# Q/K three-way bf16 split in the attention phase: double-buffered part tiles, with the middle rounding moved from the Pool engine to the Scalar engine

A Trainium2 kernel in raw Bass, reviewed for correctness before it was run.

## The reference

~~~python
import numpy as np
import jax
import jax.numpy as jnp
def _softmax(x, axis=-1):
    return jax.nn.softmax(x, axis=axis)
def _gelu(x):
    return jax.nn.gelu(x, approximate=True)
def _silu(x):
    return jax.nn.silu(x)
def _sigmoid(x):
    return jax.nn.sigmoid(x)
def _layernorm(x, axis=-1, eps=1e-05):
    m = jnp.mean(x, axis=axis, keepdims=True)
    v = jnp.var(x, axis=axis, keepdims=True)
    return (x - m) / jnp.sqrt(v + eps)
def _scatter_add(tgt, idx, src, axis=0):
    return tgt.at[idx].add(src)
def _segment_sum(src, seg, n):
    return jax.ops.segment_sum(src, seg, n)
kernel_name = 'mk_macaron_d1_jaxref_r8_251d3d'
def setup_inputs(seed: int=0):
    np.random.seed(seed)
    _w = jnp.asarray
    def _L0_attn_setup():
        import jax, jax.numpy as jnp
        import numpy as np
        B, T, C, H = (2, 256, 128, 16)
        R = 32
        LORA_SCALE = 0.5
        HD = C // H
        def lora_linear(x, w, b, la, lb):
            return x @ w.T + b + LORA_SCALE * (x @ la.T @ lb.T)
        key = jax.random.key(seed)
        ks = jax.random.split(key, 8)
        std = 0.02
        return {'x': jax.random.normal(ks[0], (B, T, C), jnp.float32), 'w_attn': jax.random.normal(ks[1], (3 * C, C), jnp.float32) * std, 'b_attn': jnp.zeros((3 * C,), jnp.float32), 'la_attn': jax.random.normal(ks[2], (R, C), jnp.float32) * std, 'lb_attn': jax.random.normal(ks[3], (3 * C, R), jnp.float32) * std, 'w_proj': jax.random.normal(ks[4], (C, C), jnp.float32) * std, 'b_proj': jnp.zeros((C,), jnp.float32), 'la_proj': jax.random.normal(ks[5], (R, C), jnp.float32) * std, 'lb_proj': jax.random.normal(ks[6], (C, R), jnp.float32) * std}
    _L0_attn_in = _L0_attn_setup()
    def _L0_ffn_setup():
        import jax, jax.numpy as jnp
        import numpy as np
        NUM_EXPERTS = 8
        IN_FEATURES = 128
        HIDDEN_FEATURES = 512
        GATE_DIM = 16
        EPS = 0.0001
        key = jax.random.key(seed)
        ks = jax.random.split(key, 7)
        hidden_states = jax.random.normal(ks[0], (1, 256, IN_FEATURES), dtype=jnp.float32)
        wg_red = jax.random.normal(ks[1], (GATE_DIM, IN_FEATURES), dtype=jnp.float32) * 0.02
        wg = jax.random.normal(ks[2], (NUM_EXPERTS, GATE_DIM), dtype=jnp.float32)
        w1 = jax.random.uniform(ks[3], (NUM_EXPERTS, IN_FEATURES, HIDDEN_FEATURES), dtype=jnp.float32)
        b1 = jax.random.uniform(ks[4], (NUM_EXPERTS, HIDDEN_FEATURES), dtype=jnp.float32)
        w2 = jax.random.uniform(ks[5], (NUM_EXPERTS, HIDDEN_FEATURES, IN_FEATURES), dtype=jnp.float32)
        b2 = jax.random.uniform(ks[6], (NUM_EXPERTS, IN_FEATURES), dtype=jnp.float32)
        return {'hidden_states': hidden_states, 'wg_red': wg_red, 'wg': wg, 'w1': w1, 'b1': b1, 'w2': w2, 'b2': b2}
    _L0_ffn_in = _L0_ffn_setup()
    _d = {'L0_attn_x': _L0_attn_in['x'], 'L0_attn_w_attn': _L0_attn_in['w_attn'], 'L0_attn_b_attn': _L0_attn_in['b_attn'], 'L0_attn_la_attn': _L0_attn_in['la_attn'], 'L0_attn_lb_attn': _L0_attn_in['lb_attn'], 'L0_attn_w_proj': _L0_attn_in['w_proj'], 'L0_attn_b_proj': _L0_attn_in['b_proj'], 'L0_attn_la_proj': _L0_attn_in['la_proj'], 'L0_attn_lb_proj': _L0_attn_in['lb_proj'], 'L0_ffn_wg_red': _L0_ffn_in['wg_red'], 'L0_ffn_wg': _L0_ffn_in['wg'], 'L0_ffn_w1': _L0_ffn_in['w1'], 'L0_ffn_b1': _L0_ffn_in['b1'], 'L0_ffn_w2': _L0_ffn_in['w2'], 'L0_ffn_b2': _L0_ffn_in['b2']}
    _x0 = _d['L0_attn_x']
    _d['L0_attn_x'] = jax.random.normal(jax.random.fold_in(jax.random.key(seed), 1), (4, 1024, 128), dtype=_x0.dtype)
    del _x0
    return _d
def reference(L0_attn_x, L0_attn_w_attn, L0_attn_b_attn, L0_attn_la_attn, L0_attn_lb_attn, L0_attn_w_proj, L0_attn_b_proj, L0_attn_la_proj, L0_attn_lb_proj, L0_ffn_wg_red, L0_ffn_wg, L0_ffn_w1, L0_ffn_b1, L0_ffn_w2, L0_ffn_b2):
    def _L0_attn_ref(x, w_attn, b_attn, la_attn, lb_attn, w_proj, b_proj, la_proj, lb_proj):
        import jax, jax.numpy as jnp
        import numpy as np
        B, T, C, H = (2, 256, 128, 16)
        R = 32
        LORA_SCALE = 0.5
        HD = C // H
        def lora_linear(x, w, b, la, lb):
            return x @ w.T + b + LORA_SCALE * (x @ la.T @ lb.T)
        Bsz, Tlen, Cdim = x.shape
        qkv = lora_linear(x, w_attn, b_attn, la_attn, lb_attn)
        q, k, v = jnp.split(qkv, 3, axis=2)
        rs = lambda t: t.reshape(Bsz, Tlen, H, HD).transpose(0, 2, 1, 3)
        q, k, v = (rs(q), rs(k), rs(v))
        att = jnp.einsum('bhqd,bhkd->bhqk', q, k) * (1.0 / np.sqrt(HD))
        causal = jnp.tril(jnp.ones((Tlen, Tlen), dtype=bool))
        att = jnp.where(causal[None, None], att, -jnp.inf)
        att = jax.nn.softmax(att, axis=-1)
        y = jnp.einsum('bhqk,bhkd->bhqd', att, v)
        y = y.transpose(0, 2, 1, 3).reshape(Bsz, Tlen, Cdim)
        return lora_linear(y, w_proj, b_proj, la_proj, lb_proj)
    def _L0_ffn_ref(hidden_states, wg_red, wg, w1, b1, w2, b2):
        import jax, jax.numpy as jnp
        import numpy as np
        NUM_EXPERTS = 8
        IN_FEATURES = 128
        HIDDEN_FEATURES = 512
        GATE_DIM = 16
        EPS = 0.0001
        b, t, c = hidden_states.shape
        x = hidden_states.reshape(-1, c)
        xr = x @ wg_red.T
        wg_unit = wg / jnp.maximum(jnp.linalg.norm(wg, axis=1, keepdims=True), EPS)
        logits = xr @ wg_unit.T
        gates = jax.nn.softmax(logits, axis=1)
        indices_s = jnp.argmax(gates, axis=1)
        scores = jnp.max(gates, axis=1)
        E = wg.shape[0]
        out = jnp.zeros_like(x)
        for e in range(E):
            mask = (indices_s == e).astype(x.dtype)[:, None]
            h = jax.nn.gelu(x @ w1[e] + b1[e], approximate=False)
            out = out + mask * (h @ w2[e] + b2[e])
        out = out * scores[:, None]
        return out.reshape(b, t, c)
    x = L0_attn_x
    x = x + 0.5 * _L0_ffn_ref(_layernorm(x, axis=-1), L0_ffn_wg_red, L0_ffn_wg, L0_ffn_w1, L0_ffn_b1, L0_ffn_w2, L0_ffn_b2)
    x = x + _L0_attn_ref(_layernorm(x, axis=-1), L0_attn_w_attn, L0_attn_b_attn, L0_attn_la_attn, L0_attn_lb_attn, L0_attn_w_proj, L0_attn_b_proj, L0_attn_la_proj, L0_attn_lb_proj)
    x = x + 0.5 * _L0_ffn_ref(_layernorm(x, axis=-1), L0_ffn_wg_red, L0_ffn_wg, L0_ffn_w1, L0_ffn_b1, L0_ffn_w2, L0_ffn_b2)
    return x
_drawn_inputs = setup_inputs
def setup_inputs(seed=0):
    import zlib
    import numpy as np
    out = dict(_drawn_inputs(seed))
    spreads = {'L0_attn_b_attn': (0.0, 0.8), 'L0_attn_b_proj': (0.0, 1.657)}
    factors = {'L0_attn_w_attn': 8.0,
     'L0_attn_la_attn': 8.0,
     'L0_attn_lb_attn': 8.0,
     'L0_attn_w_proj': 8.0,
     'L0_attn_la_proj': 8.0,
     'L0_attn_lb_proj': 8.0,
     'L0_ffn_b1': 4.024,
     'L0_ffn_b2': 22.454}
    for name, (base, spread) in spreads.items():
        noise = np.random.default_rng([zlib.crc32(name.encode()), seed]).standard_normal(out[name].shape)
        drawn = base * np.exp(spread * noise) if base else spread * noise
        out[name] = jnp.asarray(drawn.astype(out[name].dtype))
    for name, factor in factors.items():
        out[name] = (out[name] * factor).astype(out[name].dtype)
    return out
~~~

## The kernel before

This version passed the check below.

Parts that the change does not touch are left out, as marked.

~~~python
from contextlib import ExitStack
import concourse.bass as bass
from concourse import mybir
P = 128
ALU = mybir.AluOpType
ACT = mybir.ActivationFunctionType
F32 = mybir.dt.float32
BF16 = mybir.dt.bfloat16
I32 = mybir.dt.int32
U32 = mybir.dt.uint32
AX_X = mybir.AxisListType.X
LN_EPS = 1e-5
NORM_EPS = 1e-4
LORA_SCALE = 0.5
BRANCH = 0.5
STAGE = 3
LOWEST = -3.0e38
HEADS = 16
G4 = 4
DMA = 16
Q_PARTS = (0, 0, 0, 1, 1, 1, 2)
K_PARTS = (0, 1, 2, 0, 1, 2, 0)
STACK_RUNS = 3
def macaron_kernel(nc, x, w_attn, b_attn, la_attn, lb_attn, w_proj, b_proj, la_proj, lb_proj,
                   wg_red, wg, w1, b1, w2, b2, out):
    B, T, C = x.shape
    N = B * T
    NT = N // P
    NG = NT // G4
    E, _, F = w1.shape
    FK = F // P
    GD = wg.shape[1]
    R = la_attn.shape[0]
    NS = NT + E - 1
    HD = C // HEADS
    SCALE = float(HD) ** -0.5
    QUADS = HEADS // 4
    QT = T // P
    CW = 512
    NCH = T // CW
    DIAG = CW // P
    SR = len(Q_PARTS) * HD
    KR = SR + 3
    STEPS = [(c, j) for c in range(NCH) for j in range(DIAG * (c + 1))]
    NSTEP = len(STEPS)
    CHUNKS = [(i, kc, pr, hh) for i in range(QT) for kc in range(i // DIAG + 1) for pr in range(2) for hh in range(2)]
    NP1 = len(CHUNKS)
    MAX_PER = NP1 // NSTEP
    MAX_LEAD = 6
    MAX_ITEMS = NP1 + 1
    NQ = B * QUADS
    PRING = 3
    assert C == P and NP1 % NSTEP == 0 and NSTEP % PRING == 0 and NT % 8 == 0
    assert NP1 % (N // CW - NCH) == 0 and MAX_PER == 4 and MAX_LEAD % 2 == 0 and DIAG % 2 == 0
    def diag(t):
        c, j = STEPS[t]
        return j >= DIAG * c
    def width(t):
        c, j = STEPS[t]
        return CW - P * max(0, j - DIAG * c)
    NDIAG = sum(diag(t) for t in range(NSTEP))
    with ExitStack() as ctx:
        def sb(name, shape, dt):
            return ctx.enter_context(nc.sbuf_tensor(name, shape, dt))
        def sem(name):
            return ctx.enter_context(nc.semaphore(name))
        def dram(name, shape, dt):
            return nc.dram_tensor(name, shape, dt, kind="Internal").ap()
        ps = ctx.enter_context(nc.psum_tensor("ps", [P, 8, 512], F32))
# ... lines 70 to 87 left out
        starts = sb("starts", [1, NS], F32)
        stats = sb("stats", [P, NT, 6], F32)
        lnw = sb("lnw", [P, 6, NT], F32)
        mean = sb("mean", [P, NT], F32)
        rstd = sb("rstd", [P, NT], F32)
        logit = sb("logit", [P, NT, E], F32)
        gtmp = sb("gtmp", [P, NT, E], F32)
        slot_of = sb("slot_of", [P, NT, E], F32)
        gexp = sb("gexp", [P, NT, E], F32)
        gmax = sb("gmax", [P, 3, NT], F32)
        score = sb("score", [P, NT], F32)
        onehot = sb("onehot", [P, NT, E], BF16)
        scanA = sb("scanA", [P, NT // 2 + NT, E], F32)
        scanB = sb("scanB", [P, NT // 2 + NT, E], F32)
        cnt_i = sb("cnt_i", [P, 2, E], I32)
        padA = sb("padA", [P, E // 2 + E], F32)
        padB = sb("padB", [P, E // 2 + E], F32)
        ebase = sb("ebase", [P, E], F32)
        pos_f = sb("pos_f", [P, NT], F32)
        pos = sb("pos", [P, NT], I32)
        ecmp = sb("ecmp", [1, NS, E - 1], F32)
        etab_f = sb("etab_f", [1, NS], F32)
        etab = sb("etab", [1, NS], I32)
        AW = 2 * (4 * 2 * T // 2) + 4 * QT * P + PRING * 4 * CW
        arena = sb("arena", [P, AW], F32)
        def carve(at, words):
            assert at + words <= AW
            return arena[:, at:at + words], at + words
        gath, at = carve(0, NT * C)
        xin, at = carve(at, 4 * C)
        xs, at = carve(at, 2 * P)
        hid, at = carve(at, 2 * F)
        hT, at = carve(at, 2 * F)
        yr, at = carve(at, 4 * C)
        gath = gath.rearrange("p (a c) -> p a c", a=NT)
        xin = xin.rearrange("p (r c) -> p r c", r=4)
        xs = xs.rearrange("p (r c) -> p r c", r=2)
        hid = hid.rearrange("p (r c) -> p r c", r=2)
        hT = hT.rearrange("p (r k c) -> p r k c", r=2, k=FK)
        yr = yr.rearrange("p (r c) -> p r c", r=4)
        q_stk, at = carve(0, 4 * 2 * T // 2)
        k_stk, at = carve(at, 4 * 2 * T // 2)
        v_aug, at = carve(at, 4 * QT * P)
        prob, _ = carve(at, PRING * 4 * CW)
        vf, at = carve(at, 2 * CW)
        rf, at = carve(at, 2 * CW)
        parts, at = carve(at, 3 * CW)
        q_stk = q_stk.bitcast(BF16).rearrange("p (s r t) -> p s r t", s=4, r=2)
        k_stk = k_stk.bitcast(BF16).rearrange("p (s r t) -> p s r t", s=4, r=2)
        v_aug = v_aug.rearrange("p (s j h d) -> p s j h d", s=4, j=QT, h=4)
        prob = prob.rearrange("p (s g h n) -> p s g h n", s=PRING, g=2, h=2)
        vf = vf.rearrange("p (r n) -> p r n", r=2)
        rf = rf.rearrange("p (r n) -> p r n", r=2)
        parts = parts.bitcast(BF16).rearrange("p (r s n) -> p r s n", r=2, s=3)
        v_all = sb("v_all", [P, NT, C], F32)
        yraw = sb("yraw", [P, NCH, CW], F32)
        rden = sb("rden", [P, NCH, DIAG, 4], F32)
        junk = sb("junk", [P, 2, 512], BF16)
        mx = sb("mx", [P, 2, 4, QT], F32)
        mx0 = sb("mx0", [P, 4, QT], F32)
        nm = sb("nm", [4 * QT, 3, P], F32)
        nm_parts = sb("nm_parts", [4 * QT, 3, P], BF16)
        wattn_in, at = carve(at, 3 * C)
        la_in, at = carve(at, C)
        lb_in, at = carve(at, 3 * R)
        wproj_in, at = carve(at, C)
        lap_in, at = carve(at, C)
        lbp_in, at = carve(at, R)
        lbT, at = carve(at, 4 * C)
        wattn_in = wattn_in.rearrange("p (j c) -> p j c", j=3)
        lb_in = lb_in.rearrange("p (j r) -> p j r", j=3)
        la_in, lap_in, lbT = la_in[0:R], lap_in[0:R], lbT[0:R]
        wgred_in = sb("wgred_in", [GD, C], F32)
        wg_in = sb("wg_in", [E, GD], F32)
        wg_sq = sb("wg_sq", [E, GD], F32)
        wg_n = sb("wg_n", [E, 3], F32)
        wg_unit = sb("wg_unit", [E, GD], F32)
        wgT = sb("wgT", [GD, E], F32)
        BF_W = E * (F + C) // P
# ... lines 167 to 172 left out
        stack_d = dram("stack_d", [2, HEADS, SR, N], BF16)
        nm_d = dram("nm_d", [3, 4 * QT, P], BF16)
        x_dram = x.rearrange("b t c -> (b t) c").rearrange("(a p) c -> p a c", p=P)
        out_dram = out.rearrange("b t c -> (b t) c").rearrange("(a p) c -> p a c", p=P)
        BW1 = E * F // P
        block = ctx.enter_context(nc.Block())
        TILE_STEPS = NS + 3
        FIRST = 8
        LAST = FIRST + 4 * ((NS - FIRST) // 4)
        def tile_steps(eng, step):
            for s in range(FIRST):
                step(s, s % 4, s // 4)
            with eng.Fori(FIRST // 4, LAST // 4) as turn:
                for r in range(4):
                    step(turn * 4 + r, r, turn)
# ... lines 188 to 193 left out
        def per_ring(r):
            return (NS - r + 3) // 4
        x_in = [sem(f"x_in{g}") for g in range(4)]
        w1_in, w2_in, small_in, gate_in, bias_i, bias_out, bias_back = (
            sem(n) for n in ("w1_in", "w2_in", "small_in", "gate_in", "bias_i", "bias_out", "bias_back"))
        consts, zeros_done, slots_clear = sem("consts"), sem("zeros_done"), sem("slots_clear")
        CONSTS = 16
        bn_done, etab_done, root_in, root_done = sem("bn_done"), sem("etab_done"), sem("root_in"), sem("root_done")
        dve = sem("dve")
        wprep_pe, wprep_got = sem("wprep_pe"), sem("wprep_got")
        bias_split = sem("bias_split")
        z_ready, zt_put, zt_got = sem("z_ready"), sem("zt_put"), sem("zt_got")
        logits_done, gate_sub, gate_exp, onehot_done, counted, pos_done = (
            sem(n) for n in ("logits_done", "gate_sub", "gate_exp", "onehot_done", "counted", "pos_done"))
        scattered = sem("scattered")
        slot_in = [sem(f"slot_in{r}") for r in range(4)]
        xt_put, xt_got, up_done, gelu_done, ht_put, ht_got, down_done, y_got = (
            sem(n) for n in ("xt_put", "xt_got", "up_done", "gelu_done", "ht_put", "ht_got", "down_done", "y_got"))
        y_out = [sem(f"y_out{r}") for r in range(4)]
        gathered = [sem(f"gathered{g}") for g in range(4)]
        moe_added, out_done = sem("moe_added"), sem("out_done")
        SMALL_LOADS = 9
        wt_put, wt_got = sem("wt_put"), sem("wt_got")
        qk_put, v32_got, hi_got, rest_got, mid_got, parts_done = (
            sem(n) for n in ("qk_put", "v32_got", "hi_got", "rest_got", "mid_got", "parts_done"))
        qk_out = [sem("q_out"), sem("k_out")]
        v_mul, v_got, k_ones, v_ones = sem("v_mul"), sem("v_got"), sem("k_ones"), sem("v_ones")
        stack_in = [sem(f"stack_in{s}") for s in range(4)]
        quad_free, vaug_in = sem("quad_free"), sem("vaug_in")
        max_mul, max_free, max_done = sem("max_mul"), sem("max_free"), sem("max_done")
        nm_pool, nm_done, nm_out, nm_in = sem("nm_pool"), sem("nm_done"), sem("nm_out"), sem("nm_in")
        score_mul = [sem("score_mulA"), sem("score_mulB")]
        exp_done = [sem("exp_doneA"), sem("exp_doneB")]
        causal_done, prob_free, sums_got, turned, rden_done = (
            sem(n) for n in ("causal_done", "prob_free", "sums_got", "turned", "rden_done"))
        pv_free = [sem(f"pv_free{c}") for c in range(NCH)]
        y_ready, yt_put, yt_got, proj_mul, proj_sum, att_added = (
            sem(n) for n in ("y_ready", "yt_put", "yt_got", "proj_mul", "proj_sum", "att_added"))
        passed, passed_pool = sem("passed"), sem("passed_pool")
        OUT_RUN = STACK_RUNS * DMA
        NQK = N // CW
        def quads(eng, quad):
            with eng.Fori(0, B - 1) as b:
                for r in range(QUADS):
                    quad(b, r, b * QUADS + r)
            for r in range(QUADS):
                quad(B - 1, r, (B - 1) * QUADS + r)
        BATCH_STEPS = QUADS * NSTEP
        def score_steps(eng, step, head, tail):
            def at(b, g):
                q, t = divmod(g, NSTEP)
                step(b, q, b * QUADS + q, t)
            for g in range(head):
                at(0, g)
            with eng.Fori(0, B - 1) as b:
                for g in range(head, head + BATCH_STEPS):
                    at(b, g)
            for g in range(head, BATCH_STEPS + tail):
                at(B - 1, g)
        def real(u):
            return not isinstance(u, int) or 0 <= u < NQ
        def max_chunks(t):
            n = MAX_PER * (t + MAX_LEAD)
            ahead, n = (1, n) if n < NP1 else (2, n - NP1)
            return ahead, range(n, n + MAX_PER)
        def first(u):
            return isinstance(u, int) and u == 0
        def chunk_item(u, n):
            return n if first(u) else u * MAX_ITEMS + (n - 1 + (n >= MAX_PER))
        def turn_item(u):
            return (u + 1) * MAX_ITEMS + (MAX_PER - 1 if real(u + 1) else -1)
        def chunk_bank(u, r, n):
            return 5 + (n if first(u) else r * MAX_ITEMS + n - 1 + (n >= MAX_PER)) % 2
        def turn_bank(u, r):
            return 5 + ((r + 1) * MAX_ITEMS + (MAX_PER if real(u + 1) else 0) - 1) % 2
        PV_BANK = (4, 7)
        def attention_sp(sp):
            rows = stack_d.rearrange("w h (d k) n -> w (h d) k n", d=HD)
            def store(n):
                for w in range(2):
                    sp.wait_ge(parts_done, n * 2 + (w + 1))
                    cols = slice(n * CW, (n + 1) * CW)
                    for k0, blocks, src in (((0, 3, parts[:, w, 0:1, :].broadcast_to([P, 3, CW])),
                                             (3, 3, parts[:, w, 1:2, :].broadcast_to([P, 3, CW])),
                                             (6, 1, parts[:, w, 2:3, :])),
                                            ((0, 3, parts[:, w, :, :]), (3, 3, parts[:, w, :, :]), (6, 1, parts[:, w, 0:1, :])))[w]:
                        sp.dma_start(rows[w, :, k0:k0 + blocks, cols], src).then_inc(qk_out[w], DMA)
            def load_stack(b, r, u):
                sp.wait_ge(quad_free, u + 1)
                for w, stk in ((0, q_stk), (1, k_stk)):
                    for half in range(2):
                        src = stack_d[w, 4 * r + half:4 * r + half + 3:2, :, bass.ds(b * T, T)].rearrange("h s t -> s h t")
                        sp.dma_start(stk[64 * half:64 * half + SR, r, :, :], src).then_inc(stack_in[r], DMA)
            def pass_maxima(r, u):
                sp.wait_ge(nm_done, u + 1)
                if not isinstance(u, int) or u > 0:
                    sp.wait_ge(nm_in, u * 2 * DMA)
                sp.dma_start(nm_d.rearrange("s m q -> m s q"), nm_parts[:]).then_inc(nm_out, DMA)
                sp.wait_ge(nm_out, (u + 1) * DMA)
                rows = nm_d.rearrange("s (g h i) q -> h s g (i q)", g=2, h=2)
                for half in range(2):
                    sp.dma_start(q_stk[64 * half + SR:64 * half + KR, r, :, :], rows[half]).then_inc(nm_in, DMA)
            for n in range(NCH):
                store(n)
            for w in range(2):
                sp.wait_ge(qk_out[w], NCH * OUT_RUN)
            sp.wait_ge(k_ones, 1)
            load_stack(0, 0, 0)
            load_stack(0, 1, 1)
            for n in range(NCH, NQK):
                store(n)
            for w in range(2):
                sp.wait_ge(qk_out[w], NQK * OUT_RUN)
            pass_maxima(0, 0)
            def quad(b, r, u):
                if real(u + 2):
                    load_stack(b + (r + 2) // QUADS, (r + 2) % QUADS, u + 2)
                if real(u + 1):
                    pass_maxima((r + 1) % QUADS, u + 1)
            quads(sp, quad)
        def attention_pool(pool):
            pool.wait_ge(moe_added, NT)
            pool.memset(k_stk[:], 1.0).then_inc(k_ones, 1)
            pool.memset(v_aug[:], 1.0).then_inc(v_ones, 1)
            for n in range(NQK):
                for w in range(2):
                    pool.wait_ge(rest_got, n * 2 + (w + 1))
                    if n > 0:
                        pool.wait_ge(qk_out[w], n * OUT_RUN)
                    pool.tensor_copy(parts[:, w, 1, :], rf[:, w, :]).then_inc(mid_got, 1)
            pool.wait_ge(v_got, NG)
            pool.wait_ge(v_ones, 1)
            def values(b, r, u):
                pool.wait_ge(quad_free, u + 1)
                pool.sem_inc(passed_pool, 1)
                pool.tensor_copy(v_aug[:, r, :, :, 0:HD],
                                 v_all[:, bass.ds(b * QT, QT), r * 4 * HD:(r + 1) * 4 * HD].rearrange("p j (h d) -> p j h d", h=4)).then_inc(vaug_in, 1)
            values(0, 0, 0)
            def split_maxima(u):
                pool.wait_ge(max_free, turn_item(u) + 3)
                if not first(u):
                    pool.wait_ge(nm_out, u * DMA)
                pool.sem_inc(passed_pool, 1)
                pool.tensor_copy(nm_parts[:, 0, :], nm[:, 0, :]).then_inc(nm_pool, 1)
                pool.wait_ge(nm_pool, u * 3 + 1)
                pool.tensor_tensor(nm[:, 1, :], nm[:, 0, :], nm_parts[:, 0, :], ALU.subtract).then_inc(nm_pool, 1)
                pool.wait_ge(nm_pool, u * 3 + 2)
                pool.sem_inc(passed_pool, 1)
                pool.tensor_copy(nm_parts[:, 1, :], nm[:, 1, :]).then_inc(nm_pool, 1)
                pool.wait_ge(nm_pool, u * 3 + 3)
                pool.tensor_tensor(nm_parts[:, 2, :], nm[:, 1, :], nm_parts[:, 1, :], ALU.subtract).then_inc(nm_done, 1)
            split_maxima(0)
            def quad(b, r, u):
                if real(u + 1):
                    values(b + (r + 1) // QUADS, (r + 1) % QUADS, u + 1)
                for t in range(NSTEP):
                    if t == NSTEP - MAX_LEAD and real(u + 1):
                        split_maxima(u + 1)
                    if diag(t):
                        for g in range(2):
                            pool.wait_ge(exp_done[g], u * NSTEP + (t + 1))
                            pool.sem_inc(passed_pool, 1)
                            tri = prob[:, t % PRING, g, :, 0:P]
                            pool.affine_select(out=tri, in_=tri, compare_op=ALU.is_ge, fill=0.0, base=0,
                                               pattern=[[0, 2], [1, P]], channel_multiplier=-1).then_inc(causal_done, 1)
            quads(pool, quad)
        def attention_act(act):
            act.wait_ge(small_in, SMALL_LOADS * DMA)
            for n in range(NQK):
                for w in range(2):
                    act.wait_ge(qk_put, n * 2 + (w + 1))
                    if n > 0:
                        act.wait_ge(parts_done, n * 2 + (w - 1))
                        act.wait_ge(qk_out[w], n * OUT_RUN)
                    act.activation(vf[:, w, :], ps[:, 2 + w, :], ACT.Identity, bias=b_qkv[:, w:w + 1]).then_inc(v32_got, 1)
                    act.wait_ge(v32_got, n * 2 + (w + 1))
                    act.copy(parts[:, w, 0, :], vf[:, w, :]).then_inc(hi_got, 1)
            for w in range(2):
                act.wait_ge(qk_out[w], NQK * OUT_RUN)
            def take_sums(u, c):
                act.wait_ge(prob_free, u * NSTEP + (PRING + (DIAG, NSTEP)[c]))
                act.copy(yraw[:, c, :], ps[:, PV_BANK[c], :]).then_inc(sums_got, 1)
            def step(b, q, u, t):
                n = width(t)
                if real(u):
                    for g in range(2):
                        act.wait_ge(score_mul[g], u * NSTEP + (t + 1))
                        act.wait_ge(prob_free, u * NSTEP + (t + 1))
                        act.activation(prob[:, t % PRING, g, :, 0:n], ps[:, 2 * g:2 * g + 2, 0:n], ACT.Exp,
                                       scale=SCALE).then_inc(exp_done[g], 1)
                if t == 0 and real(u - 1):
                    take_sums(u - 1, 1)
                if t == DIAG and real(u):
                    take_sums(u, 0)
            score_steps(act, step, 2, 2)
            for g in range(NG):
                act.wait_ge(yt_put, g + 1)
                act.copy(zT[:, g * 512:(g + 1) * 512], ps[:, g % 2, :]).then_inc(yt_got, 1)
        def prepare_attention(v, put, own):
            v.wait_ge(wt_put, 1)
            put(v.tensor_copy(w_all[:], ps[:, 6, :]))
            v.tensor_copy(lbT[:], ps[0:R, 7, :]).then_inc(wt_got, 1)
            v.wait_ge(wt_put, 2)
            own()
            v.scalar_tensor_tensor(out=w_all[:], in0=ps[:, 6, :], scalar=LORA_SCALE, in1=w_all[:],
                                   op0=ALU.mult, op1=ALU.add).then_inc(wt_got, 1)
        def attention_dve(v, moments):
            for g in range(NG):
                v.wait_ge(v_mul, g + 1)
                v.tensor_tensor(v_all[:, G4 * g:G4 * (g + 1), :], ps[:, 4 + g % 2, :].rearrange("p (a c) -> p a c", a=G4),
                                bv_all[:].unsqueeze(1).broadcast_to([P, G4, C]), ALU.add).then_inc(v_got, 1)
            def qk_rest(n):
                for w in range(2):
                    v.wait_ge(hi_got, n * 2 + (w + 1))
                    v.tensor_tensor(rf[:, w, :], vf[:, w, :], parts[:, w, 0, :], ALU.subtract).then_inc(rest_got, 1)
            def qk_low(n):
                for w in range(2):
                    v.wait_ge(mid_got, n * 2 + (w + 1))
                    v.tensor_tensor(parts[:, w, 2, :], rf[:, w, :], parts[:, w, 1, :], ALU.subtract).then_inc(parts_done, 1)
            def maxima(u, r, chunks):
                for n in chunks:
                    i, kc, pr, hh = CHUNKS[n]
                    keys = min(512, (i + 1) * P - kc * 512)
                    item = chunk_item(u, n)
                    v.wait_ge(max_mul, item + 1)
                    bank = ps[:, chunk_bank(u, r, n), 0:keys]
                    h = 2 * pr + hh
                    if kc == i // DIAG:
                        v.wait_ge(max_free, item + 1)
                        v.sem_inc(passed, 1)
                        v.tensor_tensor_reduce(out=junk[:, n % 2, 0:keys], in0=bank, in1=causal[:, 512 - keys:512], scale=1.0,
                                               scalar=LOWEST, op0=ALU.add, op1=ALU.max,
                                               accum_out=mx[:, r % 2, h, i:i + 1]).then_inc(max_free, 1)
                    else:
                        v.tensor_reduce(mx0[:, h, i:i + 1], bank, AX_X, ALU.max).then_inc(max_free, 1)
            def join_maxima(u, r):
                v.wait_ge(max_free, chunk_item(u, NP1 - 1) + 3)
                both = mx[:, r % 2, :, DIAG:]
                v.tensor_tensor(both, both, mx0[:, :, DIAG:], ALU.max).then_inc(max_done, 1)
            def negate_maxima(u, r):
                if not first(u):
                    v.wait_ge(nm_done, u)
                v.wait_ge(max_mul, turn_item(u) + 1)
                v.tensor_scalar(nm[:, 0, :], ps[0:4 * QT, turn_bank(u, r), 0:P], -1.0, None, ALU.mult).then_inc(max_free, 1)
            def divide(b, q, u, c):
                r = q % QUADS
                v.wait_ge(turned, u * NCH + (c + 1))
                sums = ps[:, PV_BANK[c], :].rearrange("p (a h d) -> p a h d", a=DIAG, h=4)
                v.reciprocal(rden[:, c], sums[:, :, :, HD]).then_inc(rden_done, 1)
                v.wait_ge(rden_done, u * NCH + (c + 1))
                t0 = (b + (q - r) // QUADS) * QT + DIAG * c
                v.tensor_tensor(z_sb[:, bass.ds(t0, DIAG), r * 4 * HD:(r + 1) * 4 * HD].rearrange("p a (h d) -> p a h d", h=4),
                                sums[:, :, :, 0:HD], rden[:, c].unsqueeze(3).broadcast_to([P, DIAG, 4, HD]), ALU.mult).then_inc(pv_free[c], 1)
            for n in range(NCH):
                qk_rest(n)
                qk_low(n)
            per = NP1 // (NQK - NCH)
            for n in range(NCH, NQK):
                qk_rest(n)
                at = (n - NCH) * per
                maxima(0, 0, range(at, at + per // 2))
                qk_low(n)
# ... lines 456 to 473 left out
            for g in range(NG):
# ... lines 475 to 477 left out
                v.wait_ge(proj_sum, g + 1)
                v.tensor_tensor(xg, xg, bp_all[:].unsqueeze(1).broadcast_to([P, G4, C]), ALU.add).then_inc(att_added, 1)
                if g % 2:
                    v.wait_ge(att_added, g + 1)
# ... lines 482 to 493 left out
        def attention_pe(pe):
            pe.wait_ge(wt_got, 2)
            pe.sem_inc(quad_free, 4)
            pe.sem_inc(max_free, 2)
            for c in range(NCH):
                pe.sem_inc(pv_free[c], 1)
            pe.sem_inc(prob_free, PRING)
            pe.wait_ge(zt_got, 2 * NG)
            for g in range(NG):
# ... lines 503 to 508 left out
            def project(n):
                for w in range(2):
                    if n > 0:
                        pe.wait_ge(v32_got, n * 2 + (w - 1))
                    pe.matmul(ps[:, 2 + w, :], w_all[:, w * C:(w + 1) * C], zT[:, n * CW:(n + 1) * CW], start=True, stop=True).then_inc(qk_put, 1)
            def max_scores(u, r, chunks):
                for n in chunks:
                    i, kc, pr, hh = CHUNKS[n]
                    keys = min(512, (i + 1) * P - kc * 512)
                    rows = slice(64 * hh, 64 * hh + SR)
                    pe.wait_ge(max_free, chunk_item(u, n) + 1)
                    pe.matmul(ps[:, chunk_bank(u, r, n), 0:keys], q_stk[rows, r, pr, i * P:(i + 1) * P],
                              k_stk[rows, r, pr, kc * 512:kc * 512 + keys], start=True, stop=True).then_inc(max_mul, 1)
            def turn_maxima(u, r):
                pe.wait_ge(max_done, u + 1)
                pe.wait_ge(max_free, turn_item(u) + 1)
                pe.transpose(ps[0:4 * QT, turn_bank(u, r), 0:P], mx[:, r % 2, :, :].rearrange("p h i -> p (h i)"),
                             ident[:]).then_inc(max_mul, 1)
            def scores(u, r, t, g):
# ... lines 528 to 533 left out
                for hh in range(2):
                    rows = slice(64 * hh, 64 * hh + KR)
                    mm = pe.matmul(ps[:, 2 * g + hh, 0:n], k_stk[rows, r, g, j * P:(j + 1) * P],
                                   q_stk[rows, r, g, (c + 1) * CW - n:(c + 1) * CW], start=True, stop=True)
                mm.then_inc(score_mul[g], 1)
            def weigh(u, r, t):
# ... lines 540 to 550 left out
                for h in range(4):
                    mm = pe.matmul(ps[32 * h:32 * h + 32, PV_BANK[c], CW - n:CW], v_aug[:, r, j, h, :],
                                   prob[:, t % PRING, h // 2, h % 2, 0:n], start=(j == 0), stop=(j == DIAG * (c + 1) - 1))
                mm.then_inc(prob_free, 1)
            def turn_out(u, c):
                pe.wait_ge(sums_got, u * NCH + (c + 1))
                for a in range(DIAG):
                    mm = pe.transpose(ps[:, PV_BANK[c], a * P:(a + 1) * P], yraw[:, c, a * P:(a + 1) * P], ident[:])
                    if c == NCH - 1 and a == 0:
                        mm.then_inc(quad_free, 1)
                mm.then_inc(turned, 1)
            per = NP1 // (NQK - NCH)
            for n in range(NQK):
                project(n)
                if n == NCH:
                    pe.wait_ge(v_got, NG)
                    pe.wait_ge(stack_in[0], 4 * DMA)
                if n >= NCH:
                    max_scores(0, 0, range((n - NCH) * per, (n - NCH + 1) * per))
            pe.wait_ge(v32_got, 2 * NQK)
            pe.wait_ge(stack_in[1], 4 * DMA)
            max_scores(1, 1, range(MAX_PER))
# ... lines 573 to 604 left out
            def proj(g):
# ... lines 606 to 611 left out
                mm.then_inc(proj_mul, 1)
            for c in range(NCH):
                pe.wait_ge(pv_free[c], NQ + 1)
            for g in range(NG):
# ... lines 616 to 632 left out
        def take_transposes(act, n):
            for g in range(NG):
                act.wait_ge(zt_put, NG * n + g + 1)
                act.copy(zT[:, g * 512:(g + 1) * 512], ps[:, g % 2, :]).then_inc(zt_got, 1)
        @block.sync
        def _(sp):
# ... lines 639 to 645 left out
            sp.wait_ge(zeros_done, 1)
            sp.dma_start(slots.rearrange("(j p) c -> p j c", p=P), gath[:, 0:1, :].broadcast_to([P, NS, C])).then_inc(slots_clear, DMA)
            sp.dma_start(w1_sb[:], w1.rearrange("e c f -> c e f")).then_inc(w1_in, DMA)
            sp.dma_start(w2_sb[:], w2.rearrange("e (k p) c -> p e k c", p=P)).then_inc(w2_in, DMA)
# ... lines 650 to 663 left out
            with nc.allow_non_contiguous_dma(reason="three bias values per partition"):
                sp.dma_start(b_qkv[:], b_attn.rearrange("(j p) -> p j", p=P)).then_inc(small_in, DMA)
            sp.dma_start(bv_all[:], b_attn[2 * C:].rearrange("(o c) -> o c", o=1).broadcast_to([P, C])).then_inc(small_in, DMA)
            sp.dma_start(bp_all[:], b_proj.rearrange("(o c) -> o c", o=1).broadcast_to([P, C])).then_inc(small_in, DMA)
            def moe(f):
                def step(s, r, turn):
# ... lines 670 to 740 left out
        def _(v):
# ... lines 742 to 751 left out
            def prepare():
# ... lines 753 to 758 left out
                own()
                put(v.tensor_tensor(bias_r[:, 0, :], bias_in[:], bias_parts[:, 0, :], ALU.subtract))
                own()
                put(v.tensor_copy(bias_parts[:, 1, :], bias_r[:, 0, :]))
                own()
                v.tensor_tensor(bias_parts[:, 2, :], bias_r[:, 0, :], bias_parts[:, 1, :], ALU.subtract).then_inc(bias_split, 1)
                v.wait_ge(wprep_pe, 1)
                v.tensor_copy(wgT[:], ps[0:GD, 2, 0:E]).then_inc(wprep_got, 1)
# ... lines 767 to 772 left out
            def layer_norm(n):
                v.wait_ge(bn_done, 4 * (n + 1))
                me, mo, qe, qo = (stats[:, :, k] for k in (1, 4, 2, 5))
                put(v.tensor_tensor(lnw[:, 0, :], me, mo, ALU.add))
                put(v.tensor_tensor(lnw[:, 1, :], me, mo, ALU.subtract))
                put(v.tensor_tensor(lnw[:, 2, :], qe, qo, ALU.add))
                own()
# ... lines 780 to 786 left out
                with v.Fori(0, NG) as g:
                    for a in range(G4):
                        t = g * G4 + a
                        last = v.tensor_scalar(z_sb[:, bass.ds(t, 1), :].rearrange("p a c -> p (a c)"),
                                               x_sb[:, bass.ds(t, 1), :].rearrange("p a c -> p (a c)"),
                                               mean[:, bass.ds(t, 1)], rstd[:, bass.ds(t, 1)], ALU.subtract, ALU.mult)
                    last.then_inc(z_ready, 1)
            def over_e(t):
                return t.unsqueeze(2).broadcast_to([P, NT, E])
            def route(f):
                v.wait_ge(logits_done, f + 1)
# ... lines 798 to 800 left out
                own()
                v.tensor_tensor(gtmp[:], logit[:], over_e(gmax[:, 0, :]), ALU.subtract).then_inc(gate_sub, 1)
                put(v.tensor_tensor(logit[:], logit[:], over_e(gmax[:, 0, :]), ALU.is_equal))
                own()
                put(v.tensor_tensor(logit[:], logit[:], rev[:].unsqueeze(1).broadcast_to([P, NT, E]), ALU.mult))
                own()
                put(v.tensor_reduce(gmax[:, 1, :], logit[:], AX_X, ALU.max))
# ... lines 808 to 816 left out
                H = NT // 2
# ... lines 818 to 820 left out
                own()
                src, dst, d = scanA, scanB, 1
                while d < NT:
                    put(v.tensor_tensor(dst[:, H:, :], src[:, H:, :], src[:, H - d:H + NT - d, :], ALU.add))
                    own()
                    src, dst, d = dst, src, 2 * d
                put(v.tensor_scalar(cnt_i[:, 0, :], src[:, H + NT - 1, :], float(P - 1), None, ALU.add))
                own()
                SH = P.bit_length() - 1
# ... lines 830 to 840 left out
                put(v.tensor_tensor(ebase[:], ebase[:], ends, ALU.add))
                put(v.tensor_tensor(slot_of[:], src[:, H:, :], tot, ALU.subtract))
                own()
                put(v.tensor_tensor(slot_of[:], slot_of[:], front, ALU.add))
                own()
                put(v.tensor_tensor(slot_of[:], slot_of[:], ebase[:].unsqueeze(1).broadcast_to([P, NT, E]), ALU.add))
                own()
                put(v.tensor_tensor(slot_of[:], slot_of[:], onehot[:], ALU.mult))
# ... lines 849 to 851 left out
                v.tensor_copy(pos[:], pos_f[:]).then_inc(pos_done, 1)
                put(v.tensor_tensor(ecmp[:], starts[:].unsqueeze(2).broadcast_to([1, NS, E - 1]),
                                    ends[0:1, 0:E - 1].unsqueeze(1).broadcast_to([1, NS, E - 1]), ALU.is_ge))
                own()
                put(v.tensor_reduce(etab_f[:], ecmp[:], AX_X, ALU.add))
# ... lines 857 to 899 left out
        def _(act):
# ... lines 901 to 903 left out
            def experts(f):
                base = f * NS
                def step(s, r, turn):
# ... lines 907 to 911 left out
                    if runs(s, 3):
# ... lines 913 to 915 left out
                        if not isinstance(full, int) or full > 0:
                            act.wait_ge(y_out[q], (full + f * per_ring(q)) * DMA)
                        act.copy(yr[:, q, :], ps[:, 6 + (r - 3) % 2, 0:C]).then_inc(y_got, 1)
                        act.wait_ge(y_got, s + (base - 2))
                        act.dma_start(yslots[bass.ds((s - 3) * P, P), :], yr[:, q, :]).then_inc(y_out[q], DMA)
# ... lines 921 to 1006 left out
_INS = ['L0_attn_x', 'L0_attn_w_attn', 'L0_attn_b_attn', 'L0_attn_la_attn', 'L0_attn_lb_attn', 'L0_attn_w_proj',
        'L0_attn_b_proj', 'L0_attn_la_proj', 'L0_attn_lb_proj', 'L0_ffn_wg_red', 'L0_ffn_wg', 'L0_ffn_w1',
        'L0_ffn_b1', 'L0_ffn_w2', 'L0_ffn_b2']
def kernel(**inputs):
# ... lines 1011 to 1016 left out
    for name in _INS:
        a = _np.ascontiguousarray(inputs[name])
        arrays[f"in_{name}_dram"] = a
        args.append(nc.dram_tensor(f"in_{name}_dram", a.shape, _mybir.dt.from_np(a.dtype), kind="ExternalInput").ap())
    shape = inputs["L0_attn_x"].shape
    args.append(nc.dram_tensor("out_0_dram", shape, _mybir.dt.float32, kind="ExternalOutput").ap())
# ... lines 1023 to 1026 left out
~~~

## The change

The change speeds up the stage that projects Q and K, splits each 512-column block into three bf16 parts and stores them to the DRAM stack. `parts` gains a second buffer chosen by `n % 2`, so the stores of one block can still be in flight while the next block is split. The middle rounding moves from GpSimd to ScalarE, and `vf` is released as soon as the first remainder has been taken. The store semaphores are split per buffer and operand, and the arena grows by 384 words to hold the second buffer.

~~~diff
--- before.py
+++ after.py
@@ -107,9 +107,9 @@
         pos = sb("pos", [P, NT], I32)
         ecmp = sb("ecmp", [1, NS, E - 1], F32)
         etab_f = sb("etab_f", [1, NS], F32)
         etab = sb("etab", [1, NS], I32)
-        AW = 2 * (4 * 2 * T // 2) + 4 * QT * P + PRING * 4 * CW
+        AW = 2 * (4 * 2 * T // 2) + 4 * QT * P + PRING * 4 * CW + 384
         arena = sb("arena", [P, AW], F32)
         def carve(at, words):
             assert at + words <= AW
             return arena[:, at:at + words], at + words
@@ -130,16 +130,16 @@
         v_aug, at = carve(at, 4 * QT * P)
         prob, _ = carve(at, PRING * 4 * CW)
         vf, at = carve(at, 2 * CW)
         rf, at = carve(at, 2 * CW)
-        parts, at = carve(at, 3 * CW)
+        parts, at = carve(at, 2 * 3 * CW)
         q_stk = q_stk.bitcast(BF16).rearrange("p (s r t) -> p s r t", s=4, r=2)
         k_stk = k_stk.bitcast(BF16).rearrange("p (s r t) -> p s r t", s=4, r=2)
         v_aug = v_aug.rearrange("p (s j h d) -> p s j h d", s=4, j=QT, h=4)
         prob = prob.rearrange("p (s g h n) -> p s g h n", s=PRING, g=2, h=2)
         vf = vf.rearrange("p (r n) -> p r n", r=2)
         rf = rf.rearrange("p (r n) -> p r n", r=2)
-        parts = parts.bitcast(BF16).rearrange("p (r s n) -> p r s n", r=2, s=3)
+        parts = parts.bitcast(BF16).rearrange("p (b r s n) -> p b r s n", b=2, r=2, s=3)
         v_all = sb("v_all", [P, NT, C], F32)
         yraw = sb("yraw", [P, NCH, CW], F32)
         rden = sb("rden", [P, NCH, DIAG, 4], F32)
         junk = sb("junk", [P, 2, 512], BF16)
@@ -215,9 +215,9 @@
         SMALL_LOADS = 9
         wt_put, wt_got = sem("wt_put"), sem("wt_got")
         qk_put, v32_got, hi_got, rest_got, mid_got, parts_done = (
             sem(n) for n in ("qk_put", "v32_got", "hi_got", "rest_got", "mid_got", "parts_done"))
-        qk_out = [sem("q_out"), sem("k_out")]
+        qk_out = [[sem(f"q_out{b}"), sem(f"k_out{b}")] for b in range(2)]
         v_mul, v_got, k_ones, v_ones = sem("v_mul"), sem("v_got"), sem("k_ones"), sem("v_ones")
         stack_in = [sem(f"stack_in{s}") for s in range(4)]
         quad_free, vaug_in = sem("quad_free"), sem("vaug_in")
         max_mul, max_free, max_done = sem("max_mul"), sem("max_free"), sem("max_done")
@@ -266,19 +266,23 @@
             return 5 + (n if first(u) else r * MAX_ITEMS + n - 1 + (n >= MAX_PER)) % 2
         def turn_bank(u, r):
             return 5 + ((r + 1) * MAX_ITEMS + (MAX_PER if real(u + 1) else 0) - 1) % 2
         PV_BANK = (4, 7)
+        def stored(eng, n):
+            for b in range(2):
+                for w in range(2):
+                    eng.wait_ge(qk_out[b][w], n // 2 * OUT_RUN)
         def attention_sp(sp):
             rows = stack_d.rearrange("w h (d k) n -> w (h d) k n", d=HD)
             def store(n):
                 for w in range(2):
                     sp.wait_ge(parts_done, n * 2 + (w + 1))
                     cols = slice(n * CW, (n + 1) * CW)
-                    for k0, blocks, src in (((0, 3, parts[:, w, 0:1, :].broadcast_to([P, 3, CW])),
-                                             (3, 3, parts[:, w, 1:2, :].broadcast_to([P, 3, CW])),
-                                             (6, 1, parts[:, w, 2:3, :])),
-                                            ((0, 3, parts[:, w, :, :]), (3, 3, parts[:, w, :, :]), (6, 1, parts[:, w, 0:1, :])))[w]:
-                        sp.dma_start(rows[w, :, k0:k0 + blocks, cols], src).then_inc(qk_out[w], DMA)
+                    for k0, blocks, src in (((0, 3, parts[:, n % 2, w, 0:1, :].broadcast_to([P, 3, CW])),
+                                             (3, 3, parts[:, n % 2, w, 1:2, :].broadcast_to([P, 3, CW])),
+                                             (6, 1, parts[:, n % 2, w, 2:3, :])),
+                                            ((0, 3, parts[:, n % 2, w, :, :]), (3, 3, parts[:, n % 2, w, :, :]), (6, 1, parts[:, n % 2, w, 0:1, :])))[w]:
+                        sp.dma_start(rows[w, :, k0:k0 + blocks, cols], src).then_inc(qk_out[n % 2][w], DMA)
             def load_stack(b, r, u):
                 sp.wait_ge(quad_free, u + 1)
                 for w, stk in ((0, q_stk), (1, k_stk)):
                     for half in range(2):
@@ -294,17 +298,15 @@
                 for half in range(2):
                     sp.dma_start(q_stk[64 * half + SR:64 * half + KR, r, :, :], rows[half]).then_inc(nm_in, DMA)
             for n in range(NCH):
                 store(n)
-            for w in range(2):
-                sp.wait_ge(qk_out[w], NCH * OUT_RUN)
+            stored(sp, NCH)
             sp.wait_ge(k_ones, 1)
             load_stack(0, 0, 0)
             load_stack(0, 1, 1)
             for n in range(NCH, NQK):
                 store(n)
-            for w in range(2):
-                sp.wait_ge(qk_out[w], NQK * OUT_RUN)
+            stored(sp, NQK)
             pass_maxima(0, 0)
             def quad(b, r, u):
                 if real(u + 2):
                     load_stack(b + (r + 2) // QUADS, (r + 2) % QUADS, u + 2)
@@ -314,14 +316,8 @@
         def attention_pool(pool):
             pool.wait_ge(moe_added, NT)
             pool.memset(k_stk[:], 1.0).then_inc(k_ones, 1)
             pool.memset(v_aug[:], 1.0).then_inc(v_ones, 1)
-            for n in range(NQK):
-                for w in range(2):
-                    pool.wait_ge(rest_got, n * 2 + (w + 1))
-                    if n > 0:
-                        pool.wait_ge(qk_out[w], n * OUT_RUN)
-                    pool.tensor_copy(parts[:, w, 1, :], rf[:, w, :]).then_inc(mid_got, 1)
             pool.wait_ge(v_got, NG)
             pool.wait_ge(v_ones, 1)
             def values(b, r, u):
                 pool.wait_ge(quad_free, u + 1)
@@ -362,15 +358,18 @@
             for n in range(NQK):
                 for w in range(2):
                     act.wait_ge(qk_put, n * 2 + (w + 1))
                     if n > 0:
-                        act.wait_ge(parts_done, n * 2 + (w - 1))
-                        act.wait_ge(qk_out[w], n * OUT_RUN)
+                        act.wait_ge(rest_got, n * 2 + (w - 1))
                     act.activation(vf[:, w, :], ps[:, 2 + w, :], ACT.Identity, bias=b_qkv[:, w:w + 1]).then_inc(v32_got, 1)
                     act.wait_ge(v32_got, n * 2 + (w + 1))
-                    act.copy(parts[:, w, 0, :], vf[:, w, :]).then_inc(hi_got, 1)
-            for w in range(2):
-                act.wait_ge(qk_out[w], NQK * OUT_RUN)
+                    if n > 1:
+                        act.wait_ge(qk_out[n % 2][w], n // 2 * OUT_RUN)
+                    act.copy(parts[:, n % 2, w, 0, :], vf[:, w, :]).then_inc(hi_got, 1)
+                for w in range(2):
+                    act.wait_ge(rest_got, n * 2 + (w + 1))
+                    act.copy(parts[:, n % 2, w, 1, :], rf[:, w, :]).then_inc(mid_got, 1)
+            stored(act, NQK)
             def take_sums(u, c):
                 act.wait_ge(prob_free, u * NSTEP + (PRING + (DIAG, NSTEP)[c]))
                 act.copy(yraw[:, c, :], ps[:, PV_BANK[c], :]).then_inc(sums_got, 1)
             def step(b, q, u, t):
@@ -404,13 +403,15 @@
                                 bv_all[:].unsqueeze(1).broadcast_to([P, G4, C]), ALU.add).then_inc(v_got, 1)
             def qk_rest(n):
                 for w in range(2):
                     v.wait_ge(hi_got, n * 2 + (w + 1))
-                    v.tensor_tensor(rf[:, w, :], vf[:, w, :], parts[:, w, 0, :], ALU.subtract).then_inc(rest_got, 1)
+                    if n > 0:
+                        v.wait_ge(parts_done, n * 2 + (w - 1))
+                    v.tensor_tensor(rf[:, w, :], vf[:, w, :], parts[:, n % 2, w, 0, :], ALU.subtract).then_inc(rest_got, 1)
             def qk_low(n):
                 for w in range(2):
                     v.wait_ge(mid_got, n * 2 + (w + 1))
-                    v.tensor_tensor(parts[:, w, 2, :], rf[:, w, :], parts[:, w, 1, :], ALU.subtract).then_inc(parts_done, 1)
+                    v.tensor_tensor(parts[:, n % 2, w, 2, :], rf[:, w, :], parts[:, n % 2, w, 1, :], ALU.subtract).then_inc(parts_done, 1)
             def maxima(u, r, chunks):
                 for n in chunks:
                     i, kc, pr, hh = CHUNKS[n]
                     keys = min(512, (i + 1) * P - kc * 512)
~~~

## The check

The check is the build for the chip, then a run in the instruction-level simulator with its race detector on. The run must end, and the outputs must be finite and agree with the reference within bounds. The ways it can end:

A. it passes
B. a data race: two accesses to the same memory (SBUF, PSUM or DRAM) that nothing orders, a PSUM bank conflict among them
C. a semaphore race: a wait that different increments can meet, or an increment or clear that is not ordered with a wait and can change what the wait sees
D. deadlock or hang: instructions wait on each other for ever, whether the build finds the cycle, the simulator stops, or the run times out
E. NaN or inf turns up in an output or on the way
F. wrong values: finite, but they differ from the reference by more than the check allows
G. a read of memory that was never written or still holds another tile's data, or an access out of bounds
H. the build refuses the kernel: no space, an operand or instruction that the hardware rules do not allow, or a check of the builder such as low-precision accumulation
I. the chip stops the program with an error

## The review, before the run

Sizes used: N=4096, CW=512, NQK=8, NCH=2, OUT_RUN=3·16=48, PRING=3.

**Arena layout.** `vf` is at word 12288, `rf` at 13312 and `parts` at 14336..17408. The weight inputs follow: `wattn_in` to 17792, `la_in` 17920, `lb_in` 18016, `wproj_in` 18144, `lap_in` 18272, `lbp_in` 18304, `lbT` 18816. AW is 18432+384=18816, so the assert in `carve` holds exactly. `parts` and the weight inputs do not overlap. `prob` (12288..18432) still covers vf, rf, parts and most of the weights. The `parts` view has 6144 bf16 = 2·2·3·512.

**`vf`.** ACT writes it and DVE reads it in `qk_rest`. The new wait `rest_got >= n*2 + (w - 1)` is the count after `qk_rest(n-1, w)`. ACT's own `hi` read of `vf` is covered by hi_got → DVE → rest_got.

**`rf`.** DVE writes it; ACT (mid) and DVE (low) read it. Before rewriting, DVE waits `parts_done >= n*2 + (w - 1)`, its own `qk_low(n-1, w)`. That instruction had waited on `mid_got`, so ACT's read is finished too.

**`parts`, reuse of a buffer.**
- High: `act.wait_ge(qk_out[n % 2][w], n // 2 * OUT_RUN)` gives 48 at n=2 and 3, 96 at 4 and 5, 144 at 6 and 7. Each is exactly all earlier stores from that buffer.
- Store(n) cannot count towards that wait, because it needs `hi` of n first. Only one set of increments can satisfy it.
- Middle: ACT writes it after the same wait in its own stream.
- Low: DVE writes it after `hi_got` of n, which follows ACT's wait, so the DMA reads of n-2 are ordered.
- Store(n) waits `parts_done`. The DVE instruction behind it had waited both `hi_got` and `mid_got`, so all three parts are ready.

**Final waits.** `stored(sp, NCH)` needs 48 on all four semaphores, meaning stores 0 and 1; SP has issued no others. `stored(sp, NQK)` and `stored(act, NQK)` need 192 = 4 stores × 48, the full total. The ACT wait protects `prob` writes over vf, rf and parts. The last stores follow `parts_done` = 16, so DVE's reads are behind them as well.

**Deadlock.**
- In trip n, ACT produces both `hi` parts before it waits for `rest_got`. DVE takes both remainders before any `maxima`.
- `qk_low(n)` waits for `mid_got`, which ACT supplies without needing PE again.
- PE's `project(n+1)` needs `v32_got` and the maxima of trip n. DVE can drain those, because ACT finishes the middle parts before waiting for `qk_put` of n+1.
- SP's `store(2)` sits behind `load_stack`, which needs `k_ones` and `quad_free`. Pool and PE give both early. Nothing closes a cycle.

**Pool.** With its loop gone it reaches `values(0, 0, 0)` sooner. `v_got`, `v_ones` and `quad_free` still guard `v_aug`. `split_maxima(0)` still waits on `max_free`.

**DRAM.** Stores write disjoint columns. Batch 0 loads read columns 0..1023, from stores 0 and 1 only. Later loads follow `stored(sp, NQK)`.

**PSUM.** Banks 2 and 3 keep their `qk_put`/`v32_got` handshake. No new bank is used.

**Numerics.** The middle part is still a bf16 copy of fp32, and the low part is computed from the stored middle, so a change of engine costs no accuracy.

**Least trusted: SBUF space.** The arena adds 1536 bytes per partition. The Trainium skill's SBUF page gives about 208 KiB usable after the descriptor scratch. A rough sum:
- arena 73.5 KiB;
- about six 16 KiB tensors (x, z, zT, w1, w2, v_all), with sizes partly inferred from use;
- routing and layer-norm tiles about 12 KiB;
- yraw, junk, w_all, nm and constants about 13 KiB;
- bias rows perhaps 10 KiB.

That is near 205 to 207 KiB. It probably fits, but some declarations are not shown. Two more semaphores bring the visible count to about 100.

Chances: A 0.79, B 0.05, C 0.02, D 0.03, E 0.01, F 0.02, G 0.01, H 0.06, I 0.01.

Forecast: A

## The result

The version passed the check.

## An earlier try

An earlier version of this change failed with a semaphore race:

~~~text
SemaphoreRace: Activation (I-4662) waits for semaphore $162 q_out >= 48, which can be met by SP (I-157) (incremented it to 16), SP (I-158) (incremented it to 32), SP (I-159) (incremented it to 48) and also by SP (I-159) (incremented it to 48), SP (I-165) (incremented it to 64), SP (I-166) (incremented it to 80): on hardware the wait may pass after either.
~~~

From that version to this one:

~~~diff
--- before.py
+++ after.py
@@ -210,19 +210,19 @@
         xt_put, xt_got, up_done, gelu_done, ht_put, ht_got, down_done, y_got = (
             sem(n) for n in ("xt_put", "xt_got", "up_done", "gelu_done", "ht_put", "ht_got", "down_done", "y_got"))
         y_out = [sem(f"y_out{r}") for r in range(4)]
         gathered = [sem(f"gathered{g}") for g in range(4)]
         moe_added, out_done = sem("moe_added"), sem("out_done")
         SMALL_LOADS = 9
         wt_put, wt_got = sem("wt_put"), sem("wt_got")
         qk_put, v32_got, hi_got, rest_got, mid_got, parts_done = (
             sem(n) for n in ("qk_put", "v32_got", "hi_got", "rest_got", "mid_got", "parts_done"))
-        qk_out = [sem("q_out"), sem("k_out")]
+        qk_out = [[sem(f"q_out{b}"), sem(f"k_out{b}")] for b in range(2)]
         v_mul, v_got, k_ones, v_ones = sem("v_mul"), sem("v_got"), sem("k_ones"), sem("v_ones")
         stack_in = [sem(f"stack_in{s}") for s in range(4)]
         quad_free, vaug_in = sem("quad_free"), sem("vaug_in")
         max_mul, max_free, max_done = sem("max_mul"), sem("max_free"), sem("max_done")
         nm_pool, nm_done, nm_out, nm_in = sem("nm_pool"), sem("nm_done"), sem("nm_out"), sem("nm_in")
         score_mul = [sem("score_mulA"), sem("score_mulB")]
         exp_done = [sem("exp_doneA"), sem("exp_doneB")]
         causal_done, prob_free, sums_got, turned, rden_done = (
             sem(n) for n in ("causal_done", "prob_free", "sums_got", "turned", "rden_done"))
@@ -261,55 +261,57 @@
         def chunk_item(u, n):
             return n if first(u) else u * MAX_ITEMS + (n - 1 + (n >= MAX_PER))
         def turn_item(u):
             return (u + 1) * MAX_ITEMS + (MAX_PER - 1 if real(u + 1) else -1)
         def chunk_bank(u, r, n):
             return 5 + (n if first(u) else r * MAX_ITEMS + n - 1 + (n >= MAX_PER)) % 2
         def turn_bank(u, r):
             return 5 + ((r + 1) * MAX_ITEMS + (MAX_PER if real(u + 1) else 0) - 1) % 2
         PV_BANK = (4, 7)
+        def stored(eng, n):
+            for b in range(2):
+                for w in range(2):
+                    eng.wait_ge(qk_out[b][w], n // 2 * OUT_RUN)
         def attention_sp(sp):
             rows = stack_d.rearrange("w h (d k) n -> w (h d) k n", d=HD)
             def store(n):
                 for w in range(2):
                     sp.wait_ge(parts_done, n * 2 + (w + 1))
                     cols = slice(n * CW, (n + 1) * CW)
                     for k0, blocks, src in (((0, 3, parts[:, n % 2, w, 0:1, :].broadcast_to([P, 3, CW])),
                                              (3, 3, parts[:, n % 2, w, 1:2, :].broadcast_to([P, 3, CW])),
                                              (6, 1, parts[:, n % 2, w, 2:3, :])),
                                             ((0, 3, parts[:, n % 2, w, :, :]), (3, 3, parts[:, n % 2, w, :, :]), (6, 1, parts[:, n % 2, w, 0:1, :])))[w]:
-                        sp.dma_start(rows[w, :, k0:k0 + blocks, cols], src).then_inc(qk_out[w], DMA)
+                        sp.dma_start(rows[w, :, k0:k0 + blocks, cols], src).then_inc(qk_out[n % 2][w], DMA)
             def load_stack(b, r, u):
                 sp.wait_ge(quad_free, u + 1)
                 for w, stk in ((0, q_stk), (1, k_stk)):
                     for half in range(2):
                         src = stack_d[w, 4 * r + half:4 * r + half + 3:2, :, bass.ds(b * T, T)].rearrange("h s t -> s h t")
                         sp.dma_start(stk[64 * half:64 * half + SR, r, :, :], src).then_inc(stack_in[r], DMA)
             def pass_maxima(r, u):
                 sp.wait_ge(nm_done, u + 1)
                 if not isinstance(u, int) or u > 0:
                     sp.wait_ge(nm_in, u * 2 * DMA)
                 sp.dma_start(nm_d.rearrange("s m q -> m s q"), nm_parts[:]).then_inc(nm_out, DMA)
                 sp.wait_ge(nm_out, (u + 1) * DMA)
                 rows = nm_d.rearrange("s (g h i) q -> h s g (i q)", g=2, h=2)
                 for half in range(2):
                     sp.dma_start(q_stk[64 * half + SR:64 * half + KR, r, :, :], rows[half]).then_inc(nm_in, DMA)
             for n in range(NCH):
                 store(n)
-            for w in range(2):
-                sp.wait_ge(qk_out[w], NCH * OUT_RUN)
+            stored(sp, NCH)
             sp.wait_ge(k_ones, 1)
             load_stack(0, 0, 0)
             load_stack(0, 1, 1)
             for n in range(NCH, NQK):
                 store(n)
-            for w in range(2):
-                sp.wait_ge(qk_out[w], NQK * OUT_RUN)
+            stored(sp, NQK)
             pass_maxima(0, 0)
             def quad(b, r, u):
                 if real(u + 2):
                     load_stack(b + (r + 2) // QUADS, (r + 2) % QUADS, u + 2)
                 if real(u + 1):
                     pass_maxima((r + 1) % QUADS, u + 1)
             quads(sp, quad)
         def attention_pool(pool):
             pool.wait_ge(moe_added, NT)
@@ -355,25 +357,24 @@
             act.wait_ge(small_in, SMALL_LOADS * DMA)
             for n in range(NQK):
                 for w in range(2):
                     act.wait_ge(qk_put, n * 2 + (w + 1))
                     if n > 0:
                         act.wait_ge(rest_got, n * 2 + (w - 1))
                     act.activation(vf[:, w, :], ps[:, 2 + w, :], ACT.Identity, bias=b_qkv[:, w:w + 1]).then_inc(v32_got, 1)
                     act.wait_ge(v32_got, n * 2 + (w + 1))
                     if n > 1:
-                        act.wait_ge(qk_out[w], (n - 1) * OUT_RUN)
+                        act.wait_ge(qk_out[n % 2][w], n // 2 * OUT_RUN)
                     act.copy(parts[:, n % 2, w, 0, :], vf[:, w, :]).then_inc(hi_got, 1)
                 for w in range(2):
                     act.wait_ge(rest_got, n * 2 + (w + 1))
                     act.copy(parts[:, n % 2, w, 1, :], rf[:, w, :]).then_inc(mid_got, 1)
-            for w in range(2):
-                act.wait_ge(qk_out[w], NQK * OUT_RUN)
+            stored(act, NQK)
             def take_sums(u, c):
                 act.wait_ge(prob_free, u * NSTEP + (PRING + (DIAG, NSTEP)[c]))
                 act.copy(yraw[:, c, :], ps[:, PV_BANK[c], :]).then_inc(sums_got, 1)
             def step(b, q, u, t):
                 n = width(t)
                 if real(u):
                     for g in range(2):
                         act.wait_ge(score_mul[g], u * NSTEP + (t + 1))
                         act.wait_ge(prob_free, u * NSTEP + (t + 1))
~~~

## Which parts matter

Each of these was run through the same check:

- the change without its part at lines 318 to 372 (from `for n in range(NQK):`) of the kernel before: was refused by the build ("AssertionError: tensor_copy free size mismatch: AP[0] has 1536 elements per partition, AP[1] has 512 elements per partition /   line 1027, in kernel: macaron_kernel(nc, *args) /   line 693, in macaron_kernel: @block.gpsimd")
- the change without its part at lines 408 to 412 (from `v.tensor_tensor(rf[:, w, :], vf[:, w, :], parts[:, w, 0, :], ALU.subtr`) of the kernel before: was refused by the build ("AssertionError: tensor_tensor free size mismatch: AP[0] has 512 elements per partition, AP[2] has 1536 elements per partition /   line 739, in macaron_kernel: @block.vector /   line 893, in _: attention_dve(v, moments)")

## Why

The version passed. The place that decided it is the semaphore under the double buffer.

**Store completion against reuse of `parts`.** ACT must not write buffer `n % 2` until the stores of block n-2 have read it. The earlier try used one semaphore per operand and waited `act.wait_ge(qk_out[w], (n - 1) * OUT_RUN)`. With OUT_RUN = 48, the wait for 48 belongs to n = 2.

By then SP may have issued both store 0 and store 1. SP's first wait on completions comes only after `for n in range(NCH): store(n)`. Store 0 raises `q_out` three times and store 1 three more. The tool showed the consequence: 48 could be reached by I-157, I-158 and I-159, or by I-159, I-165 and I-166. The second set lacks two DMAs of store 0, so ACT could overwrite `parts` while they still read it.

This version gives each buffer its own semaphores and waits `act.wait_ge(qk_out[n % 2][w], n // 2 * OUT_RUN)`:
- n = 2 and 3 wait for 48, n = 4 and 5 for 96, n = 6 and 7 for 144;
- store n-1 counts on the other buffer's semaphore;
- store n cannot have been issued, since its `parts_done` depends on `hi_got` of block n, which follows this wait.

So the threshold equals everything issued on that semaphore, and no other increments can meet it. The kernel before was safe with one semaphore per operand because it had one buffer and waited for `n * OUT_RUN`, the full count issued so far.

**The joint waits.** `stored(sp, NCH)` asks for 48 on each of four semaphores, which is stores 0 and 1 and nothing else. `stored(act, NQK)` asks for 192 = 4 × 48, the full total. It keeps the first exponentials, which write `prob` over the same arena words, behind the last stores.

**`vf`.** The old guard was `parts_done`. The new one, `act.wait_ge(rest_got, n * 2 + (w - 1))`, is the count after the remainder of block n-1. That remainder is the only reader of `vf` outside ACT, and it had itself waited for `hi_got`.

**`rf`.** ACT no longer waits for `parts_done`, so DVE gained `v.wait_ge(parts_done, n * 2 + (w - 1))`. It puts the low-part read of block n-1 before the new remainder. That read had waited for `mid_got`, so ACT's read of `rf` is over too. Leaving the line out was not run.

**Progress.** In each trip ACT writes both high parts, then waits for the remainders. DVE takes both remainders before any `maxima`. Putting each middle copy straight after its high copy closes no cycle in the printed code, but ACT's wait for DVE's first remainder would then stand before the second high copy; this was not run.

**Space.** `lbT` ends at word 14336 + 3072 + 1408 = 18816, which is AW with the added 384 words. Without them the assert in `carve` would fail by this arithmetic; that was not run.

**What the other runs show.** With the Pool loop and the old ACT lines restored, the build stopped in the Pool block and refused a copy of 1536 against 512 elements, because `parts` now has a leading buffer index. With the old DVE lines restored, it refused 512 against 1536 for the same reason. They show only that these users of `parts` must take the new index. They say nothing about order; the guards on `vf` and `rf` rest on reading the code and on the clean pass.

## On a chip

The race message counts each DMA as one step of 16. The Trainium skill's page "DMA: Bandwidth & Descriptors" says that a DMA on the chip raises its semaphore in pieces and that only the full count means the data has landed; these waits ask for the full count issued, so they should hold there. Whether the change saves time, and whether ScalarE and GpSimd round to bf16 alike on the chip, rests on nothing shown.

## The review in hindsight

The forecast was right. The step that decided it is the count of `qk_out`: "Each is exactly all earlier stores from that buffer", with "Store(n) cannot count towards that wait, because it needs `hi` of n first." The earlier try failed at exactly this wait.

The review rules out store n by name, but covers store n-1 only through the words "from that buffer". Store n-1 is the later store that can be in flight, and it is harmless only because `qk_out[n % 2][w]` puts it on another semaphore. The review also names SBUF space as the place deserving least trust, on a rough sum with undeclared sizes. The build found room, and the earlier try shows that the semaphore count was a delicate point.

## What to carry to other kernels

When a single buffer becomes a double buffer, recount every DMA completion wait: a threshold that used to mean "all issued so far" now means "all but the newest", and the newest transfer's increments can meet it. Give each buffer its own completion semaphore, and check that the buffer's next transfer cannot be issued before the wait has passed, so that the threshold again equals everything issued on it. When a guard is loosened on one engine, list each buffer the old wait protected indirectly and find the line that protects it now. An added dimension must be carried into every user; the build caught two missed ones only because the sizes differed.
